# A change to a kernel

A Trainium2 kernel in raw Bass. Each change is traced through the code before it is run; then its result is given, and at the end why.

## The inputs

The reference program's inputs, by name, type and shape:

~~~text
x: float32 [4, 512, 512]
ctx_512: float32 [4, 512, 128]
g_xattn: float32 [2]
g_ffn: float32 [2]
L0_xattn_W_k: float32 [128, 128]
L0_xattn_b_k: float32 [128]
L0_xattn_ln_gamma: float32 [512]
L0_xattn_ln_beta: float32 [512]
L0_ffn_gate_w: float32 [8, 512]
L0_ffn_gate_up_proj: float32 [8, 384, 512]
L0_ffn_down_proj: float32 [8, 512, 192]
L0_ffn_shared_gate_w: float32 [1024, 512]
L0_ffn_shared_up_w: float32 [1024, 512]
L0_ffn_shared_down_w: float32 [512, 1024]
L0_ffn_shared_expert_gate_w: float32 [1, 512]
L1_xattn_Wc: float32 [512, 512]
L1_xattn_bc: float32 [512]
L1_ffn_gate_w: float32 [16, 512]
L1_ffn_gate_b: float32 [16]
L1_ffn_w1: float32 [16, 352, 512]
L1_ffn_b1: float32 [16, 352]
L1_ffn_w2: float32 [16, 512, 352]
L1_ffn_b2: float32 [16, 512]
L1_ffn_w3: float32 [16, 352, 512]
L1_ffn_b3: float32 [16, 352]
L1_ffn_ws1: float32 [704, 512]
L1_ffn_bs1: float32 [704]
L1_ffn_ws2: float32 [512, 704]
L1_ffn_bs2: float32 [512]
L1_ffn_ws3: float32 [704, 512]
L1_ffn_bs3: float32 [704]
~~~

## The kernel

This version passes the check below. Parts that the changes do not touch are left out, as marked.

~~~python
from contextlib import ExitStack
import numpy as np
import concourse.bass as bass
from concourse import mybir
F32 = mybir.dt.float32
F32R = mybir.dt.float32r
BF16 = mybir.dt.bfloat16
F16 = mybir.dt.float16
ALU = mybir.AluOpType
ACT = mybir.ActivationFunctionType
AX = mybir.AxisListType
P = 128
B, S, D = 4, 512, 512
NT = B * S // P
TB = S // P
KD = D // P
DC = 128
HEADS, GROUPS, HD = 16, 4, 32
HPG = HEADS // GROUPS
LN_EPS = 1e-5
# ... lines 21 to 32 stand in the diff
def flt(ap):
    return ap.bitcast(F32)
def build(nc, a):
    x_d = a["x"].rearrange("b (t p) d -> p (b t) d", p=P)
    out_d = a["out"].rearrange("b (t p) d -> p (b t) d", p=P)
    with ExitStack() as ctx:
        def sb(stack, name, shape, dt=F32):
            return stack.enter_context(nc.sbuf_tensor(name, shape, dt))
# ... lines 41 to 80 stand in the diff
        for layer in range(2):
            if layer == 1:
                cross_attention_1(nc, a, sb, locals())
            mixture(nc, a, sb, locals(), layer)
def cross_attention_0(nc, a, sb, g):
    x, ident, gates, eps, xn, ps = (g[k] for k in ("x", "ident", "gates", "eps", "xn", "ps"))
    with ExitStack() as ctx:
# ... lines 88 to 108 left out
        rden = sb(ctx, "a0_rden", [P, TB])
# ... lines 110 to 121 stand in the diff
            @block.sync
# ... lines 123 to 129 stand in the diff
                sp.dma_start(bk[:], a["a0_b"]).then_inc(par_in, 16)
                sp.dma_start(gamma[:], a["a0_gamma"].to_broadcast([P, S])).then_inc(par_in, 16)
                sp.dma_start(beta[:], a["a0_beta"].to_broadcast([P, S])).then_inc(par_in, 16)
                sp.dma_start(graw[:, 0:2], a["g_xattn"].to_broadcast([P, 2])).then_inc(par_in, 16)
                sp.dma_start(graw[:, 2:4], a["g_ffn"].to_broadcast([P, 2])).then_inc(par_in, 16)
            PARAMS = 16 * 8
            @block.gpsimd
            def _(pool):
# ... lines 138 to 143 stand in the diff
                act.wait_ge(kvT_mm, b + 1)
                act.wait_ge(sim_ready, TB * b + TB)
                act.activation(kvT[:], ps[:, 4, :], ACT.Identity, bias=bk[:, 0:1]).then_inc(kvT_ready, 1)
                act.wait_ge(kv_tr, b + 1)
                act.copy(kv[:].rearrange("p t d -> p (t d)"), ps[:, 5, :]).then_inc(kv_ready, 1)
                act.wait_ge(xn_read, TB * b + 2 * TB)
# ... lines 150 to 153 left out
            def finish_scalar(act, b):
                act.wait_ge(svar, b + 1)
                act.activation(s_dev[:], v_raw[:], ACT.Sqrt, scale=1.0 / S, bias=eps[:, 1:2]).then_inc(sdev_ready, 1)
                for t in range(TB):
                    act.wait_ge(nmx_ready, TB * b + t + 1)
                    act.activation(y[:, t, :], y[:, t, :], ACT.Exp, bias=nmx[:, t:t + 1],
# ... lines 160 to 171 stand in the diff
                finish_scalar(act, B - 1)
            @block.tensor
            def _(pe):
                pe.sem_inc(xn_read, TB)
                pe.sem_inc(sim_ready, TB)
                pe.wait_ge(par_in, PARAMS)
                with pe.Fori(0, B) as b:
# ... lines 179 to 190 left out
                    for k in range(KD):
                        mm = pe.matmul(ps[:, 4, :], kv[:, k, :], pT[:, k, :], start=(k == 0), stop=(k == KD - 1))
                    mm.then_inc(oT_mm, 1)
# ... lines 194 to 197 left out
                                  stop=True).then_inc(sim_ready, 1)
# ... lines 199 to 206 stand in the diff
                    for t in range(TB):
                        dve.wait_ge(sim_ready, TB * b + TB + t + 1)
                        dve.bn_stats(st[:, t, :], ps[:, t, :]).then_inc(st_done, 1)
# ... lines 210 to 249 left out
def cross_attention_1(nc, a, sb, g):
    x, ident, gates, rstd, nbias, ps = (g[k] for k in ("x", "ident", "gates", "rstd", "nbias", "ps"))
    UNITS = B * GROUPS
    VC = 3 * HD + 1
    A_BANK, PV_BANK, MISC = 4, 6, 7
    CUT = 256
    with ExitStack() as ctx:
        qs = sb(ctx, "a1_qs", [P, HEADS, S], F32R)
        ks = sb(ctx, "a1_ks", [P, GROUPS, S], F32R)
        kraw = sb(ctx, "a1_kraw", [3 * HD, 2, S])
# ... lines 260 to 262 left out
        vraw = sb(ctx, "a1_vraw", [P, NT, DC])
        vres = sb(ctx, "a1_vres", [P, TB, DC])
        v3 = sb(ctx, "a1_v3", [P, NT, GROUPS, VC + 1], BF16)
# ... lines 266 to 278 left out
        def sem(name):
            return ctx.enter_context(nc.semaphore("a1_" + name))
        par_in, zero_set = sem("par_in"), sem("zero")
        v_in = sem("v_in")
        k_in, strips_in, m_in = ([sem(f"{n}{i}") for i in range(2)] for n in ("k_in", "strips_in", "m_in"))
        xc_free, scaled, xc_ready, q_tr, qhi_ready, qlo_ready = (
            sem(n) for n in ("xc_free", "scaled", "xc", "q_tr", "qhi", "qlo"))
        khi_ready, klo_ready, v_step, v_ready = sem("khi"), sem("klo"), sem("v_step"), sem("v")
# ... lines 287 to 291 left out
        o_tr, oT_ready, wc_done, wc_used, x_new = (sem(n) for n in ("o_tr", "oT", "wc", "wc_used", "x_new"))
# ... lines 293 to 295 left out
        def turn(u, grp):
            return (u - grp % 2) // 2 + 1
# ... lines 298 to 317 left out
        with nc.Block() as block:
# ... lines 319 to 358 left out
            def prepare_pool(pool, u, grp, b):
                wait(pool, q_tr, u - 1)
                pool.sem_inc(xc_free, 1)
                wide = [P, TB, P]
                pool.tensor_tensor(xc[:, grp % 2, :, :].rearrange("p t (d q) -> p t d q", q=HPG),
                                   x[:, bass.ds(TB * b, TB), P * grp:P * grp + P]
                                   .rearrange("p t (q d) -> p t d q", q=HPG),
                                   rstd[:, bass.ds(TB * b, TB)].unsqueeze(2).unsqueeze(3)
                                   .to_broadcast([P, TB, HD, HPG]),
                                   ALU.mult).then_inc(scaled, 1)
                pool.wait_ge(scaled, u + 1)
                pool.sem_inc(xc_free, 1)
                pool.tensor_tensor(xc[:, grp % 2, :, :], xc[:, grp % 2, :, :],
                                   nbias[:, bass.ds(TB * b, TB)].unsqueeze(2).to_broadcast(wide),
                                   ALU.add).then_inc(xc_ready, 1)
# ... lines 374 to 378 left out
            def values_pool(pool, b):
                rows = slice(TB * b, TB * b + TB)
                raw = vraw[:, rows, :].rearrange("p t (g d) -> p t g d", g=GROUPS)
                res = vres[:].rearrange("p t (g d) -> p t g d", g=GROUPS)
                hi, mid, lo = (v3[:, rows, :, HD * i:HD * i + HD] for i in range(3))
                pool.wait_ge(v_in, 16 * B)
                if b > 0:
                    pool.wait_ge(v_ready, b)
                pool.tensor_copy(hi, raw).then_inc(v_step, 1)
                pool.wait_ge(v_step, 3 * b + 1)
                pool.tensor_tensor(res, raw, hi, ALU.subtract).then_inc(v_step, 1)
                pool.wait_ge(v_step, 3 * b + 2)
                pool.tensor_copy(mid, res).then_inc(v_step, 1)
                pool.wait_ge(v_step, 3 * b + 3)
# ... lines 393 to 415 stand in the diff
                        n = 8 * u + j
# ... lines 417 to 419 left out
                        pool.tensor_tensor(l, e, h, ALU.subtract).then_inc(lo_pool, 1)
                        if j == 5 and has_columns:
                            b3 = (0 if wc_batch is None else wc_batch + 1) + (grp + 3) // GROUPS
                            prepare_pool(pool, u + 3, (grp + 3) % GROUPS, b3)
                        if j == 1 and has_prepare:
# ... lines 425 to 434 stand in the diff
                act.wait_ge(max_tr, u + 1)
                wait(act, m_in[grp % 2], 32 * (turn(u, grp) - 1))
                act.copy(mhi[:, grp % 2, :], ps[0:HPG * TB, MISC, 0:P]).then_inc(mhi_ready, 1)
            def turn_scalar(act, b, k):
                act.wait_ge(o_tr, GROUPS * b + k + 1)
# ... lines 440 to 446 stand in the diff
                def unit(u, grp, has_prepare, has_maxima, wc_batch):
                    b = 0 if wc_batch is None else wc_batch + 1
                    for j in range(8):
# ... lines 450 to 456 left out
                        act.activation(ehi[:, j % 4, :, :], ps[:, 2 * (j % 2):2 * (j % 2) + 2, :],
# ... lines 458 to 463 stand in the diff
                            maxima_scalar(act, u + 1, (grp + 1) % GROUPS)
                batches(act, unit)
                turn_scalar(act, B - 1, GROUPS - 1)
            def prepare_tensor(pe, u, grp):
                pe.wait_ge(xc_ready, u + 1)
                for t in range(TB):
                    mm = pe.transpose(ps[:, MISC, P * t:P * t + P], xc[:, grp % 2, t, :], ident[:])
                mm.then_inc(q_tr, 1)
            def raw_tensor(pe, u, grp, steps):
                for n in steps:
                    q, t = n // TB, n % TB
                    if n == 0:
                        pe.wait_ge(strips_in[grp % 2], 48 * turn(u, grp))
                        pe.wait_ge(klo_ready, u + 1)
                    wait(pe, max_done, 16 * u + n - 1)
                    pe.matmul(ps[:, A_BANK + n % 2, :], qs[0:3 * HD, HPG * grp + q, P * t:P * t + P],
                              ks[0:3 * HD, grp, :], start=True, stop=True).then_inc(raw_ready, 1)
            def maxima_tensor(pe, u, grp):
                pe.wait_ge(max_done, 16 * u + 16)
                pe.transpose(ps[0:HPG * TB, MISC, 0:P], nmax[:, grp % 2, :], ident[:]).then_inc(max_tr, 1)
            def scores_tensor(pe, u, grp, j):
                n = 8 * u + j
                if j == 0:
                    pe.wait_ge(m_in[grp % 2], 32 * turn(u, grp))
# ... lines 488 to 495 stand in the diff
                if j % 2 == 0:
# ... lines 497 to 499 left out
                for t in range(TB):
                    for i in range(2):
                        for part in (ehi, elo):
                            mm = pe.matmul(ps[:, PV_BANK, P * t:P * t + VC], part[:, j % 4, i, P * t:P * t + P],
# ... lines 504 to 514 left out
            def wc_tensor(pe, b, t, ks=range(GROUPS)):
                if ks[0] == 0:
                    pe.wait_ge(oT_ready, GROUPS * b + GROUPS)
                for k in ks:
                    mm = pe.matmul(ps[:, MISC, :], oT[:, t, k, :], wcT[:, k, :], start=(k == 0),
                                   stop=(k == GROUPS - 1))
                if ks[-1] == GROUPS - 1:
# ... lines 522 to 528 stand in the diff
                prepare_tensor(pe, 1, 1)
# ... lines 530 to 537 stand in the diff
                        pe.wait_ge(oT_ready, GROUPS * b + number + 1)
                    else:
                        pe.wait_ge(wc_used, TB * b + number + 1)
                def unit(u, grp, has_prepare, has_maxima, wc_batch):
                    b = 0 if wc_batch is None else wc_batch + 1
                    for j in range(8):
                        if j < 7:
                            scores_tensor(pe, u, grp, j + 1)
                        raw_tensor(pe, *ahead(u, grp, j, has_prepare, has_maxima))
                        if j > 0:
                            pv_tensor(pe, u, grp, j - 1, b)
                        elif grp > 0:
# ... lines 550 to 555 stand in the diff
                            else:
# ... lines 557 to 575 left out
                        if started:
                            kind, jb, number = started
                            if kind == "turn" and j % 2 == 0:
# ... lines 579 to 586 stand in the diff
                turn_tensor(pe, B - 1, GROUPS - 1)
# ... lines 588 to 622 left out
            def wc_vector(dve, b, t):
                n = TB * b + t
                dve.wait_ge(wc_done, n + 1)
                wait(dve, x_new, n)
                dve.tensor_tensor(t_out[:], ps[:, MISC, :], bc[:], ALU.add).then_inc(wc_used, 1)
                dve.wait_ge(wc_used, n + 1)
                dve.scalar_tensor_tensor(out=x[:, bass.ds(n, 1), :], in0=t_out[:], scalar=gates[:, 1:2],
# ... lines 630 to 636 stand in the diff
                maxima_vector(dve, 0, 0, range(16))
# ... lines 638 to 674 left out
def mixture(nc, a, sb, g, layer):
    x, ident, gates, xn, ps = (g[k] for k in ("x", "ident", "gates", "xn", "ps"))
    cfg = MOE[layer]
    E, K, NG, SLOTS, BIASED = cfg["E"], cfg["K"], cfg["gates"], cfg["slots"], cfg["biased"]
    PAIRS = cfg["pairs"]
    tag = f"f{layer}_"
    tanh_g = gates[:, 2 + layer:3 + layer]
    w_d = a[tag + "w"]
    W13, W2 = 2 * KD * P, D
    EC = STRIPS * SLOTS
    with ExitStack() as ctx:
        xhi = sb(ctx, tag + "xhi", [P, KD, NT * P], F32R)
        xlo = sb(ctx, tag + "xlo", [P, KD, NT * P], F32R)
        comb = sb(ctx, tag + "comb", [P, SLOTS, NT * P])
        wraw = sb(ctx, tag + "wraw", [P, 2, W13 + W2])
        if BIASED:
# ... lines 691 to 696 stand in the diff
            gw = sb(pre, tag + "gw", [P, KD, P])
            gwhi = sb(pre, tag + "gwhi", [P, KD, P], F32R)
            gwlo = sb(pre, tag + "gwlo", [P, KD, P], F32R)
            lgT = sb(pre, tag + "lgT", [P, S])
# ... lines 701 to 707 stand in the diff
            eq = sb(pre, tag + "eq", [P, TB, E, E], BF16)
            tri = sb(pre, tag + "tri", [P, E, E])
# ... lines 710 to 718 stand in the diff
                    psem[name] = pre.enter_context(nc.semaphore(tag + "p_" + name))
                return psem[name]
            par_in, gw_zero = s("par"), s("gw_zero")
            xn_ready, xn_read, hi_ready, lo_ready = s("xn"), s("xn_read"), s("hi"), s("lo")
            gwhi_ready, gwlo_ready = s("gwhi"), s("gwlo")
# ... lines 724 to 732 stand in the diff
                    sp.dma_start(gw[:], a[tag + "gateT"].rearrange("(k p) e -> p k e", p=P)).then_inc(par_in, 16)
                    sp.dma_start(tri[:], a[f"tri{E}"].rearrange("(o a) b -> o a b", o=1)
# ... lines 735 to 753 stand in the diff
                            act.wait_ge(xn_read, TB * b + 2 * TB)
                            for k in range(KD):
                                act.copy(xhi[:, k, bass.ds(S * b, S)], ps[:, 4 * u + k, :]).then_inc(hi_ready, 1)
                    with act.Fori(0, B) as b:
                        act.wait_ge(lgT_mm, b + 1)
                        act.copy(lgT[:], ps[:, 0, :]).then_inc(lgT_ready, 1)
                    act.wait_ge(shifted, 1)
                    act.activation(pr[:], lg[:, :, 0:E], ACT.Exp).then_inc(exp_done, 1)
                    if layer == 0:
                        act.activation(red[:], lg[:, :, E], ACT.Exp, scale=-1.0).then_inc(exp_done, 1)
                    with act.Fori(0, NT // 2) as i:
                        for u in range(2):
                            T = 2 * i + u
                            act.wait_ge(cwx_tr, T + 1)
                            act.copy(comb[:, :, bass.ds(P * T, P)],
# ... lines 769 to 776 stand in the diff
                    with pe.Fori(0, B // 2) as i:
                        for u in range(2):
                            b = 2 * i + u
                            pe.wait_ge(lo_ready, KD * b + KD)
                            for t in range(TB):
                                pe.wait_ge(xn_ready, TB * b + t + 1)
                                for k in range(KD):
                                    mm = pe.transpose(ps[:, 4 * u + k, P * t:P * t + P],
# ... lines 785 to 801 left out
                    with pe.Fori(0, NT // 2) as i:
                        for u in range(2):
                            T = 2 * i + u
                            pe.wait_ge(cwx_ready, T + 1)
                            pe.wait_ge(comb_ready, T + 1)
                            for q in range(SLOTS):
                                mm = pe.transpose(ps[:, u, P * q:P * q + P],
                                                  cwx[:, u, STRIPS * q:STRIPS * q + STRIPS, :]
# ... lines 810 to 834 stand in the diff
                        for u in range(2):
                            b = 2 * i + u
                            for k in range(KD):
                                dve.wait_ge(hi_ready, KD * b + k + 1)
                                dve.tensor_tensor(xlo[:, k, bass.ds(S * b, S)], ps[:, 4 * u + k, :],
                                                  flt(xhi[:, k, bass.ds(S * b, S)]),
                                                  ALU.subtract).then_inc(lo_ready, 1)
                    with dve.Fori(0, B) as b:
                        dve.wait_ge(lg_tr, b + 1)
                        dve.tensor_copy(lg[:, bass.ds(TB * b, TB), :],
                                        ps[:, 1, :].rearrange("p (t e) -> p t e", t=TB)[:, :, 0:NG]
                                        ).then_inc(lg_ready, 1)
                    dve.wait_ge(lg_ready, B + 1)
                    wide = [P, NT, E]
                    link(dve.tensor_reduce(red[:], lg[:, :, 0:E], AX.X, ALU.max))
                    dve.tensor_tensor(lg[:, :, 0:E], lg[:, :, 0:E], red[:].unsqueeze(2).to_broadcast(wide),
                                      ALU.subtract).then_inc(shifted, 1)
                    dve.wait_ge(exp_done, 2 if layer == 0 else 1)
                    if layer == 0:
# ... lines 854 to 861 stand in the diff
                    sel = pr
                    if BIASED:
                        link(dve.tensor_tensor(bi[:], pr[:], gb[:].unsqueeze(1).to_broadcast(wide), ALU.add))
# ... lines 865 to 875 left out
                    link(dve.scalar_tensor_tensor(out=cw[:, :, 0:E], in0=rank[:], scalar=float(K), in1=pr[:],
                                                  op0=ALU.is_lt, op1=ALU.mult))
                    if layer == 0:
                        link(dve.tensor_reduce(red[:], cw[:, :, 0:E], AX.X, ALU.add))
# ... lines 880 to 901 stand in the diff
    tag = f"f{layer}_"
    tanh_g = gates[:, 2 + layer:3 + layer]
    w_d = a[tag + "w"]
    W13 = 2 * KD * P
# ... lines 906 to 909 left out
    hid = sb(ctx, tag + "hid", [P, 2, S])
# ... lines 911 to 914 left out
        bias_ready = sem("bias")
    w13hi_ready, w13_ready, w2hi_ready, w2_ready = sem("w13hi"), sem("w13"), sem("w2hi"), sem("w2")
    raw_free = [sem("raw_free0"), sem("raw_free1")]
    gate_mm, up_mm, silu_done, comb_done, act_done = (
        sem(n) for n in ("gate_mm", "up_mm", "silu", "combined", "act"))
# ... lines 920 to 924 left out
        for n, slots in cfg["loops"]:
# ... lines 926 to 928 left out
    with nc.Block() as block:
# ... lines 930 to 971 left out
        def _(pool):
            for p0, n_pairs, slots, c0 in loops():
                with pool.Fori(0, n_pairs) as i:
                    p = i + p0
                    for h in range(2):
                        pool.wait_ge(w13hi_ready, 2 * p + h + 1)
                        pool.tensor_tensor(w13lo[:, h, :, :, :].rearrange("p w k m -> p (w k m)"),
                                           wraw[:, h, 0:W13],
                                           flt(w13hi[:, h, :, :, :].rearrange("p w k m -> p (w k m)")),
                                           ALU.subtract).then_inc(w13_ready, 1)
                    for t in range(B):
# ... lines 983 to 990 stand in the diff
                                pool.wait_ge(w2hi_ready, 2 * p + h + 1)
                                pool.tensor_tensor(w2lo[:, h, :], wraw[:, h, W13:W13 + D], flt(w2hi[:, h, :]),
                                                   ALU.subtract).then_inc(w2_ready, 1)
                                pool.wait_ge(w2_ready, 2 * p + h + 1)
                                pool.sem_inc(raw_free[h], 1)
# ... lines 996 to 1043 left out
        def _(pe):
# ... lines 1045 to 1060 left out
            def down(p, t):
# ... lines 1062 to 1065 left out
                for c in range(TB):
# ... lines 1067 to 1073 left out
                    mm.then_inc(down_mm, 1)
            for p0, n_pairs, slots, c0 in loops():
                with pe.Fori(0, n_pairs) as i:
                    for what in ORDER:
                        (up if what[0] == "U" else down)(i + p0, int(what[1]))
def strip_chunks(w, e0, n_blocks):
# ... lines 1080 to 1097 stand in the diff
    from concourse import mybir as _mybir
    from concourse.bass_utils import run_bass_kernel_spmd as _run
# ... lines 1100 to 1107 stand in the diff
        "a1_wcT": v["L1_xattn_Wc"].T, "a1_bc": v["L1_xattn_bc"].reshape(1, D),
        "ident": _np.eye(P, dtype=_np.float32),
        "tri8": _np.tril(_np.ones((8, 8), _np.float32), -1),
        "tri16": _np.tril(_np.ones((16, 16), _np.float32), -1),
    }
    f0, f1 = MOE
    gu = v["L0_ffn_gate_up_proj"]
# ... lines 1115 to 1129 stand in the diff
        w = _np.concatenate(ws).T
        full[:, :w.shape[1]] = w
        return full
# ... lines 1133 to 1145 left out
~~~

## The check

Each version is built for the chip and then run in the instruction-level simulator with its race detector on. The run must end, and the outputs must be finite and agree with the reference within bounds. A version can fail by a data race, a semaphore race, a deadlock, NaN or inf, wrong values, a read of memory that it has not written, or a refusal by the build. The simulator fills memory that was never written with NaN and refuses most reads of bytes that still belong to an earlier tile.

## Change 1, to the kernel above

~~~diff
--- before.py
+++ after.py
@@ -21,12 +21,13 @@
 SIM_EPS = 1e-6
 SIM_SCALE = float(S) ** -0.5
 ATT_SCALE = float(HD) ** -0.5
+BIAS_ROW = 64
 STRIPS = 4
 MOE = [
     dict(E=8, K=2, H=192, HS=1024, gates=9, slots=3, biased=False,
          loops=[(6, (0, 1)), (4, (2, 2))]),
     dict(E=16, K=6, H=352, HS=704, gates=16, slots=4, biased=True,
-         loops=[(11, (0, 1)), (11, (2, 3)), (3, None)]),
+         loops=[(11, (0, 1)), (11, (2, 3)), (2, None), (1, (None, "last"))]),
 ]
 for m in MOE:
     m["pairs"] = sum(n for n, _ in m["loops"])
@@ -41,40 +42,45 @@
         x = sb(ctx, "x_res", [P, NT, D])
         ident = sb(ctx, "ident", [P, P])
         gates = sb(ctx, "gates", [P, 4])
+        stats = sb(ctx, "stats", [P, NT, 6])
         eps = sb(ctx, "eps", [P, 2])
-        stats = sb(ctx, "stats", [P, NT, 6])
-        msum = sb(ctx, "msum", [P, NT])
-        mdif = sb(ctx, "mdif", [P, NT])
-        vraw = sb(ctx, "vraw", [P, NT])
-        std = sb(ctx, "std", [P, NT])
+        msum = sb(ctx, "msum", [P, TB])
+        mdif = sb(ctx, "mdif", [P, TB])
+        vraw = sb(ctx, "vraw", [P, TB])
+        std = sb(ctx, "std", [P, TB])
+        inv = sb(ctx, "inv", [P, TB])
         rstd = sb(ctx, "rstd", [P, NT])
         nbias = sb(ctx, "nbias", [P, NT])
         xn = sb(ctx, "xn", [P, TB, D])
         ps = ctx.enter_context(nc.psum_tensor("ps", [P, 8, 512], F32))
         s_stats, s_small, s_var, s_std, s_ln = (
             ctx.enter_context(nc.semaphore(n)) for n in ("ln_stats", "ln_small", "ln_var", "ln_std", "ln_ready"))
-        def row_stats_vector(dve, nth):
-            with dve.Fori(0, NT) as t:
-                dve.bn_stats(stats[:, t, :], x[:, t, :]).then_inc(s_stats, 1)
-            dve.wait_ge(s_stats, NT * (nth + 1))
-            dve.tensor_tensor(msum[:], stats[:, :, 1], stats[:, :, 4], ALU.add)
-            dve.tensor_tensor(mdif[:], stats[:, :, 1], stats[:, :, 4], ALU.subtract)
-            dve.tensor_tensor(vraw[:], stats[:, :, 2], stats[:, :, 5], ALU.add).then_inc(s_small, 1)
-            dve.wait_ge(s_small, 3 * nth + 1)
+        def row_stats(dve, nth, b):
+            n = B * nth + b
+            at = bass.ds(TB * b, TB)
+            for t in range(TB):
+                dve.bn_stats(stats[:, bass.ds(TB * b + t, 1), :], x[:, bass.ds(TB * b + t, 1), :]).then_inc(s_stats, 1)
+            dve.wait_ge(s_stats, TB * n + TB)
+            dve.tensor_tensor(msum[:], stats[:, at, 1], stats[:, at, 4], ALU.add)
+            dve.tensor_tensor(mdif[:], stats[:, at, 1], stats[:, at, 4], ALU.subtract)
+            dve.tensor_tensor(vraw[:], stats[:, at, 2], stats[:, at, 5], ALU.add).then_inc(s_small, 1)
+            dve.wait_ge(s_small, 3 * n + 1)
             dve.tensor_tensor(mdif[:], mdif[:], mdif[:], ALU.mult).then_inc(s_small, 1)
-            dve.wait_ge(s_small, 3 * nth + 2)
+            dve.wait_ge(s_small, 3 * n + 2)
             dve.scalar_tensor_tensor(out=vraw[:], in0=mdif[:], scalar=D / 4.0, in1=vraw[:],
                                      op0=ALU.mult, op1=ALU.add).then_inc(s_var, 1)
-            dve.wait_ge(s_std, nth + 1)
-            dve.reciprocal(rstd[:], std[:]).then_inc(s_small, 1)
-            dve.wait_ge(s_small, 3 * nth + 3)
-            dve.scalar_tensor_tensor(out=nbias[:], in0=msum[:], scalar=-0.5, in1=rstd[:],
+            dve.wait_ge(s_std, n + 1)
+            dve.reciprocal(inv[:], std[:]).then_inc(s_small, 1)
+            dve.wait_ge(s_small, 3 * n + 3)
+            dve.tensor_scalar(rstd[:, at], inv[:], 1.0, None, ALU.mult)
+            dve.scalar_tensor_tensor(out=nbias[:, at], in0=msum[:], scalar=-0.5, in1=inv[:],
                                      op0=ALU.mult, op1=ALU.mult).then_inc(s_ln, 1)
-        def row_stats_scalar(act, nth):
-            act.wait_ge(s_var, nth + 1)
+            dve.wait_ge(s_ln, n + 1)
+        def deviation(act, nth, b):
+            act.wait_ge(s_var, B * nth + b + 1)
             act.activation(std[:], vraw[:], ACT.Sqrt, scale=1.0 / D, bias=eps[:, 0:1]).then_inc(s_std, 1)
         def normalise(act, t, T, nth, s_xn):
-            act.wait_ge(s_ln, nth + 1)
+            act.wait_ge(s_ln, B * nth + 1)
             act.activation(xn[:, t, :], x[:, T, :], ACT.Identity, scale=rstd[:, bass.ds(T, 1)],
                            bias=nbias[:, bass.ds(T, 1)]).then_inc(s_xn, 1)
         cross_attention_0(nc, a, sb, locals())
@@ -110,12 +116,13 @@
         coef = sb(ctx, "a0_coef", [P, TB])
         def sem(name):
             return ctx.enter_context(nc.semaphore("a0_" + name))
-        x_in, par_in, eps_set = sem("x_in"), sem("par_in"), sem("eps_set")
+        x_in, par_in = [sem(f"x_in{b}") for b in range(B)], sem("par_in")
         gates_ready, gamma_done = sem("gates"), sem("gamma_done")
         xn_ready, xn_read = sem("xn"), sem("xn_read")
         kvT_mm, kvT_ready, kv_tr, kv_ready = sem("kvT_mm"), sem("kvT"), sem("kv_tr"), sem("kv")
         pT_ready, oT_mm, oT_ready = sem("pT"), sem("oT_mm"), sem("oT")
         sim_ready, sim_used = sem("sim"), sem("sim_used")
+        eps_set = sem("eps_set")
         st_done, chain, svar, sdev_ready = sem("st"), sem("chain"), sem("svar"), sem("sdev")
         scaled, nmx_ready, exp_done, x_new = sem("scaled"), sem("nmx"), sem("exp"), sem("x_new")
         with nc.Block() as block:
@@ -123,7 +130,7 @@
             def _(sp):
                 for b in range(B):
                     sp.dma_start(x[:, TB * b:TB * b + TB, :],
-                                 g["x_d"][:, TB * b:TB * b + TB, :]).then_inc(x_in, 16)
+                                 g["x_d"][:, TB * b:TB * b + TB, :]).then_inc(x_in[b], 16)
                 sp.dma_start(ident[:], a["ident"]).then_inc(par_in, 16)
                 sp.dma_start(wkT[:], a["a0_wT"]).then_inc(par_in, 16)
                 sp.dma_start(ctxT[:], a["ctxT"].rearrange("b d s -> d b s")).then_inc(par_in, 16)
@@ -138,6 +145,7 @@
                 pool.memset(eps[:, 0:1], LN_EPS)
                 pool.memset(eps[:, 1:2], SIM_EPS).then_inc(eps_set, 1)
             def prepare_scalar(act, b):
+                act.wait_ge(g["s_ln"], b + 1)
                 for t in range(TB):
                     act.wait_ge(xn_read, TB * b + t + 1)
                     g["normalise"](act, t, TB * b + t, 0, xn_ready)
@@ -160,12 +168,13 @@
                                    accum_out=den[:, t:t + 1]).then_inc(exp_done, 1)
             @block.scalar
             def _(act):
+                act.wait_ge(eps_set, 1)
+                g["deviation"](act, 0, 0)
                 act.wait_ge(par_in, PARAMS)
-                act.wait_ge(eps_set, 1)
                 act.activation(gates[:], graw[:], ACT.Tanh).then_inc(gates_ready, 1)
-                g["row_stats_scalar"](act, 0)
-                act.wait_ge(g["s_ln"], 1)
                 prepare_scalar(act, 0)
+                for b in range(1, B):
+                    g["deviation"](act, 0, b)
                 with act.Fori(0, B - 1) as b:
                     prepare_scalar(act, b + 1)
                     finish_scalar(act, b)
@@ -199,8 +208,9 @@
             @block.vector
             def _(dve):
                 dve.sem_inc(sim_used, TB)
-                dve.wait_ge(x_in, 16 * B)
-                g["row_stats_vector"](dve, 0)
+                for b in range(B):
+                    dve.wait_ge(x_in[b], 16)
+                    g["row_stats"](dve, 0, b)
                 dve.wait_ge(par_in, PARAMS)
                 dve.wait_ge(gates_ready, 1)
                 with dve.Fori(0, B) as b:
@@ -393,23 +403,19 @@
                 pool.tensor_tensor(lo, res, mid, ALU.subtract).then_inc(v_ready, 1)
             @block.gpsimd
             def _(pool):
-                pool.memset(flt(qs[3 * HD:P, :, :]), 0.0)
-                pool.memset(flt(ks[3 * HD:P, :, :]), 0.0).then_inc(zero_set, 1)
+                pool.memset(flt(ks[3 * HD:3 * HD + 2, :, :]), 1.0).then_inc(zero_set, 1)
                 pool.wait_ge(zero_set, 1)
-                pool.memset(flt(ks[3 * HD:3 * HD + 2, :, :]), 1.0).then_inc(zero_set, 1)
+                pool.memset(v3[:, :, :, 3 * HD:3 * HD + 2], 1.0).then_inc(zero_set, 1)
                 pool.wait_ge(zero_set, 2)
-                pool.memset(v3[:, :, :, 3 * HD:3 * HD + 2], 1.0).then_inc(zero_set, 1)
-                pool.wait_ge(zero_set, 3)
-                values_pool(pool, 0)
-                pool.wait_ge(g["s_ln"], 3)
-                prepare_pool(pool, 0, 0, 0)
-                prepare_pool(pool, 1, 1, 0)
-                pool.wait_ge(xc_ready, 2)
                 keys_pool(pool, 0, 0)
                 keys_pool(pool, 1, 1)
-                prepare_pool(pool, 2, 2, 0)
+                values_pool(pool, 0)
+                pool.wait_ge(g["s_ln"], 2 * B + 1)
+                for u in range(3):
+                    prepare_pool(pool, u, u, 0)
                 for b in range(1, B):
                     values_pool(pool, b)
+                pool.wait_ge(g["s_ln"], 2 * B + B)
                 def unit(u, grp, has_prepare, has_maxima, wc_batch):
                     has_columns = has_prepare and not (isinstance(u, int) and u + 3 == UNITS)
                     for j in range(8):
@@ -425,10 +431,11 @@
                             pool.wait_ge(lo_pool, n + 1)
                             keys_pool(pool, u + 2, (grp + 2) % GROUPS)
                 batches(pool, unit)
+            def keys_scalar(act, u, grp):
+                act.wait_ge(k_in[grp % 2], 48 * turn(u, grp))
+                act.copy(ks[0:3 * HD, grp, :], kraw[:, grp % 2, :]).then_inc(khi_ready, 1)
             def prepare_scalar(act, u, grp):
-                act.wait_ge(k_in[grp % 2], 48 * turn(u, grp))
                 act.wait_ge(q_tr, u + 1)
-                act.copy(ks[0:3 * HD, grp, :], kraw[:, grp % 2, :]).then_inc(khi_ready, 1)
                 wait(act, strips_in[grp % 2], 48 * (turn(u, grp) - 1))
                 act.mul(qhi[:, grp % 2, :], ps[:, MISC, :], ATT_SCALE).then_inc(qhi_ready, 1)
             def maxima_scalar(act, u, grp):
@@ -440,7 +447,10 @@
                 act.copy(oT[:, :, k, :], ps[:, MISC, :].rearrange("p (t s) -> p t s", t=TB)).then_inc(oT_ready, 1)
             @block.scalar
             def _(act):
-                g["row_stats_scalar"](act, 2)
+                keys_scalar(act, 0, 0)
+                keys_scalar(act, 1, 1)
+                for b in range(B):
+                    g["deviation"](act, 2, b)
                 prepare_scalar(act, 0, 0)
                 prepare_scalar(act, 1, 1)
                 maxima_scalar(act, 0, 0)
@@ -458,6 +468,8 @@
                                        ACT.Exp).then_inc(exp_done, 1)
                         if j in (3, 7) and job(grp, j - 1, b) and job(grp, j - 1, b)[0] == "turn":
                             turn_scalar(act, *job(grp, j - 1, b)[1:])
+                        if j == 0 and has_prepare:
+                            keys_scalar(act, u + 2, (grp + 2) % GROUPS)
                         if j == 1 and has_prepare:
                             prepare_scalar(act, u + 2, (grp + 2) % GROUPS)
                         if j == 5 and has_maxima:
@@ -488,8 +500,8 @@
                 wait(pe, exp_done, n - 1)
                 for i in range(2):
                     c = 2 * (j % 2) + i
-                    mm = pe.matmul(ps[:, 2 * (j % 2) + i, :], ks[:, grp, P * c:P * c + P],
-                                   qs[:, HPG * grp + j // 2, :], start=True, stop=True)
+                    mm = pe.matmul(ps[:, 2 * (j % 2) + i, :], ks[0:3 * HD + 2, grp, P * c:P * c + P],
+                                   qs[0:3 * HD + 2, HPG * grp + j // 2, :], start=True, stop=True)
                 mm.then_inc(sc_ready, 1)
             def pv_tensor(pe, u, grp, j, b):
                 n = 8 * u + j
@@ -522,7 +534,7 @@
                     mm.then_inc(wc_done, 1)
             @block.tensor
             def _(pe):
-                pe.wait_ge(zero_set, 3)
+                pe.wait_ge(zero_set, 2)
                 pe.wait_ge(par_in, 32)
                 prepare_tensor(pe, 0, 0)
                 pe.wait_ge(qlo_ready, 1)
@@ -530,8 +542,9 @@
                 raw_tensor(pe, 0, 0, range(16))
                 pe.wait_ge(qlo_ready, 2)
                 maxima_tensor(pe, 0, 0)
-                raw_tensor(pe, 1, 1, range(8))
+                raw_tensor(pe, 1, 1, range(2))
                 scores_tensor(pe, 0, 0, 0)
+                raw_tensor(pe, 1, 1, range(2, 8))
                 pe.wait_ge(v_ready, B)
                 def job_read(pe, kind, b, number):
                     if kind == "turn":
@@ -550,6 +563,8 @@
                             pv_tensor(pe, u - 1, grp - 1, 7, b)
                         elif wc_batch is not None:
                             pv_tensor(pe, u - 1, GROUPS - 1, 7, b - 1)
+                        if j == 7 and has_maxima:
+                            scores_tensor(pe, u + 1, (grp + 1) % GROUPS, 0)
                         if j == 0 and has_prepare:
                             if last_job(grp, b):
                                 job_read(pe, *last_job(grp, b))
@@ -579,8 +594,6 @@
                                 turn_tensor(pe, jb, number)
                             if kind == "tile":
                                 wc_tensor(pe, jb, number, range(2 * (j % 2), 2 * (j % 2) + 2))
-                        if j == 7 and has_maxima:
-                            scores_tensor(pe, u + 1, (grp + 1) % GROUPS, 0)
                 batches(pe, unit)
                 pv_tensor(pe, UNITS - 1, GROUPS - 1, 7, B - 1)
                 pe.wait_ge(oT_ready, GROUPS * B - 1)
@@ -630,7 +643,8 @@
                                          in1=x[:, bass.ds(n, 1), :], op0=ALU.mult, op1=ALU.add).then_inc(x_new, 1)
             @block.vector
             def _(dve):
-                g["row_stats_vector"](dve, 2)
+                with dve.Fori(0, B) as b:
+                    g["row_stats"](dve, 2, b)
                 dve.wait_ge(par_in, 32)
                 prepare_vector(dve, 0, 0)
                 prepare_vector(dve, 1, 1)
@@ -691,6 +705,7 @@
             b13 = sb(ctx, tag + "b13", [P, 2, 2 * PAIRS])
         def sem(name):
             return ctx.enter_context(nc.semaphore(tag + name))
+        last_comb = xn[:].rearrange("p t d -> p (t d)")
         raw_in = [sem("raw_in0"), sem("raw_in1")]
         bias_in = sem("bias_in")
         with ExitStack() as pre:
@@ -701,7 +716,7 @@
             lg = sb(pre, tag + "lg", [P, NT, NG])
             pr = sb(pre, tag + "pr", [P, NT, E])
             bi = sb(pre, tag + "bi", [P, NT, E])
-            cw = sb(pre, tag + "cw", [P, NT, max(EC, 17)])
+            cw = sb(pre, tag + "cw", [P, NT, EC])
             red = sb(pre, tag + "red", [P, NT])
             rank = sb(pre, tag + "rank", [P, NT, E])
             gt = sb(pre, tag + "gt", [P, TB, E, E], BF16)
@@ -710,9 +725,7 @@
             cwx = sb(pre, tag + "cwx", [P, 2, EC, 32])
             if BIASED:
                 gb = sb(pre, tag + "gb", [P, E])
-                b2 = sb(pre, tag + "b2", [E + 1, D])
-                cwT = sb(pre, tag + "cwT", [E + 1, 2, P])
-                cwx1 = sb(pre, tag + "cwx1", [P, 2, E + 1])
+                cwx1 = sb(pre, tag + "cwx1", [P, 2, P])
             psem = {}
             def s(name):
                 if name not in psem:
@@ -724,9 +737,8 @@
             lgT_mm, lgT_ready, lg_tr, lg_ready = s("lgT_mm"), s("lgT"), s("lg_tr"), s("lg")
             chain, shifted, exp_done, cw_ready = s("chain"), s("shifted"), s("exp"), s("cw")
             cwx_ready, cwx_tr, comb_ready = s("cwx"), s("cwx_tr"), s("comb")
-            cwT_tr, cwT_ready, b2_mm, b2_used = s("cwT_tr"), s("cwT"), s("b2_mm"), s("b2_used")
-            x_new = s("x_new")
-            PARAMS = 16 * (4 if BIASED else 2)
+            ones_set, last_tr, last_ready = s("ones"), s("last_tr"), s("last")
+            PARAMS = 16 * (3 if BIASED else 2)
             with nc.Block() as block:
                 @block.sync
                 def _(sp):
@@ -735,19 +747,18 @@
                                  .to_broadcast([P, E, E])).then_inc(par_in, 16)
                     if BIASED:
                         sp.dma_start(gb[:], a[tag + "gb"].to_broadcast([P, E])).then_inc(par_in, 16)
-                        sp.dma_start(b2[:], a[tag + "b2"]).then_inc(par_in, 16)
                         sp.dma_start(b13[:], a[tag + "b13"]).then_inc(bias_in, 16)
                     for h in range(2):
                         sp.dma_start(wraw[:, h, :], w_d[h, :, :]).then_inc(raw_in[h], 16)
                 @block.scalar
                 def _(act):
-                    g["row_stats_scalar"](act, 2 * layer + 1)
                     act.wait_ge(par_in, PARAMS)
                     act.copy(gwhi[:], gw[:]).then_inc(gwhi_ready, 1)
-                    act.wait_ge(g["s_ln"], 2 * layer + 2)
                     with act.Fori(0, B // 2) as i:
                         for u in range(2):
                             b = 2 * i + u
+                            g["deviation"](act, 2 * layer + 1, b)
+                            act.wait_ge(g["s_ln"], B * (2 * layer + 1) + b + 1)
                             for t in range(TB):
                                 act.wait_ge(xn_read, TB * b + t + 1)
                                 g["normalise"](act, t, TB * b + t, 2 * layer + 1, xn_ready)
@@ -769,8 +780,8 @@
                                      ps[:, u, 0:SLOTS * P].rearrange("p (s n) -> p s n", s=SLOTS)
                                      ).then_inc(comb_ready, 1)
                             if BIASED:
-                                act.wait_ge(cwT_tr, T + 1)
-                                act.copy(cwT[:, u, :], ps[0:E + 1, 2 + u, 0:P]).then_inc(cwT_ready, 1)
+                                act.wait_ge(last_tr, T + 1)
+                                act.copy(last_comb[:, bass.ds(P * T, P)], ps[:, 2 + u, 0:P]).then_inc(last_ready, 1)
                 @block.tensor
                 def _(pe):
                     pe.sem_inc(xn_read, TB)
@@ -810,25 +821,26 @@
                                                   .rearrange("p e r -> p (e r)"), ident[:])
                             mm.then_inc(cwx_tr, 1)
                             if BIASED:
-                                pe.transpose(ps[0:E + 1, 2 + u, 0:P], cwx1[:, u, :], ident[:]).then_inc(cwT_tr, 1)
-                                pe.wait_ge(cwT_ready, T + 1)
-                                pe.wait_ge(b2_used, T + 1)
-                                pe.matmul(ps[:, 4 + u, :], cwT[:, u, :], b2[:], start=True,
-                                          stop=True).then_inc(b2_mm, 1)
+                                pe.wait_ge(last_ready, T + 1)
+                                pe.transpose(ps[:, 2 + u, 0:P], cwx1[:, u, :], ident[:]).then_inc(last_tr, 1)
                 @block.gpsimd
                 def _(pool):
                     pool.sem_inc(comb_ready, 2)
+                    if BIASED:
+                        pool.sem_inc(last_ready, 2)
+                        pool.memset(cwx1[:, :, 0:BIAS_ROW + E + 1], 1.0)
+                        pool.memset(cwx1[:, :, BIAS_ROW + E + 1:P], 0.0).then_inc(ones_set, 1)
                 @block.vector
                 def _(dve):
                     dve.sem_inc(lo_ready, 2 * KD)
                     dve.sem_inc(lg_ready, 1)
-                    dve.sem_inc(b2_used, 2)
                     count = [0]
                     def link(ins):
                         count[0] += 1
                         ins.then_inc(chain, 1)
                         dve.wait_ge(chain, count[0])
-                    g["row_stats_vector"](dve, 2 * layer + 1)
+                    with dve.Fori(0, B) as b:
+                        g["row_stats"](dve, 2 * layer + 1, b)
                     dve.wait_ge(gwhi_ready, 1)
                     dve.tensor_tensor(gwlo[:], gw[:], flt(gwhi[:]), ALU.subtract).then_inc(gwlo_ready, 1)
                     with dve.Fori(0, B // 2) as i:
@@ -854,8 +866,6 @@
                         link(dve.tensor_scalar(red[:], red[:], 1.0, None, ALU.add))
                         link(dve.reciprocal(red[:], red[:]))
                         link(dve.tensor_copy(cw[:, :, E:E + 4], red[:].unsqueeze(2).to_broadcast([P, NT, 4])))
-                    else:
-                        link(dve.memset(cw[:, :, E:E + 1], 1.0))
                     link(dve.tensor_reduce(red[:], pr[:], AX.X, ALU.add))
                     link(dve.reciprocal(red[:], red[:]))
                     link(dve.tensor_tensor(pr[:], pr[:], red[:].unsqueeze(2).to_broadcast(wide), ALU.mult))
@@ -880,22 +890,19 @@
                         link(dve.reciprocal(red[:], red[:]))
                         link(dve.tensor_tensor(cw[:, :, 0:E], cw[:, :, 0:E],
                                                red[:].unsqueeze(2).to_broadcast(wide), ALU.mult))
+                    if BIASED:
+                        dve.wait_ge(ones_set, 1)
                     with dve.Fori(0, NT // 2) as i:
                         for u in range(2):
                             T = 2 * i + u
                             dve.wait_ge(comb_ready, T + 1)
                             if BIASED:
-                                dve.wait_ge(b2_used, T + 1)
-                                dve.tensor_copy(cwx1[:, u, :], cw[:, T, 0:E + 1])
+                                dve.wait_ge(last_ready, T + 1)
+                                dve.tensor_copy(cwx1[:, u, BIAS_ROW:BIAS_ROW + E], cw[:, T, 0:E])
                             dve.tensor_copy(cwx[:, u, :, :], cw[:, T, 0:EC].unsqueeze(2).to_broadcast([P, EC, 32])
                                             ).then_inc(cwx_ready, 1)
-                            if BIASED:
-                                dve.wait_ge(b2_mm, T + 1)
-                                dve.scalar_tensor_tensor(out=x[:, T, :], in0=ps[:, 4 + u, :], scalar=tanh_g,
-                                                         in1=x[:, T, :], op0=ALU.mult,
-                                                         op1=ALU.add).then_inc(b2_used, 1)
-        experts(nc, a, sb, g, layer, ctx, sem, xhi, xlo, comb, wraw, b13 if BIASED else None, raw_in, bias_in)
-def experts(nc, a, sb, g, layer, ctx, sem, xhi, xlo, comb, wraw, b13, raw_in, bias_in):
+        experts(nc, a, sb, g, layer, ctx, sem, xhi, xlo, comb, wraw, b13 if BIASED else None, raw_in, bias_in, last_comb)
+def experts(nc, a, sb, g, layer, ctx, sem, xhi, xlo, comb, wraw, b13, raw_in, bias_in, last_comb):
     x, gates, ps = (g[k] for k in ("x", "gates", "ps"))
     cfg = MOE[layer]
     BIASED, PAIRS = cfg["biased"], cfg["pairs"]
@@ -983,8 +990,11 @@
                         if slots is not None:
                             for h in range(2):
                                 pool.wait_ge(silu_done, 2 * B * p + 2 * t + h + 1)
-                                pool.tensor_tensor(hid[:, h, :], hid[:, h, :],
-                                                   comb[:, slots[h], S * t:S * t + S],
+                                if slots[h] is None:
+                                    pool.sem_inc(comb_done, 1)
+                                    continue
+                                tile = last_comb if slots[h] == "last" else comb[:, slots[h], :]
+                                pool.tensor_tensor(hid[:, h, :], hid[:, h, :], tile[:, S * t:S * t + S],
                                                    ALU.mult).then_inc(comb_done, 1)
                         if t == 0:
                             for h in range(2):
@@ -1080,18 +1090,21 @@
     cols = w.shape[2]
     part = w[e0:e0 + 8].reshape(2, STRIPS, n_blocks, 32, cols)
     return part.transpose(2, 0, 1, 3, 4).reshape(2 * n_blocks, P, cols)
-def plain_chunks(w, chunks):
+def plain_chunks(w, chunks, last_rows=None):
     full = np.zeros((chunks * P, w.shape[1]), w.dtype)
     full[:w.shape[0]] = w
+    if last_rows is not None:
+        at = (chunks - 1) * P + BIAS_ROW
+        full[at:at + last_rows.shape[0]] = last_rows
     return full.reshape(chunks, P, w.shape[1])
-def pack(w1, w3, w2, s1, s3, s2, n_blocks, shared_chunks):
-    def rows(w, sh):
+def pack(w1, w3, w2, s1, s3, s2, n_blocks, shared_chunks, b2=None):
+    def rows(w, sh, last_rows=None):
         parts = [strip_chunks(w, e0, n_blocks) for e0 in range(0, w.shape[0], 8)]
-        return np.concatenate(parts + [plain_chunks(sh, shared_chunks)])
+        return np.concatenate(parts + [plain_chunks(sh, shared_chunks, last_rows)])
     def flip(r):
         c = r.shape[0]
         return r.transpose(0, 2, 1).reshape(c, KD, P, P).transpose(0, 2, 1, 3).reshape(c, P, KD * P)
-    return np.concatenate([flip(rows(w1, s1)), flip(rows(w3, s3)), rows(w2.transpose(0, 2, 1), s2.T)], axis=2)
+    return np.concatenate([flip(rows(w1, s1)), flip(rows(w3, s3)), rows(w2.transpose(0, 2, 1), s2.T, b2)], axis=2)
 def kernel(**inputs):
     import numpy as _np
     import concourse.bacc as _bacc
@@ -1100,8 +1113,6 @@
     v = {k: _np.asarray(w) for k, w in inputs.items()}
     arrays = {
         "x": v["x"], "ctx_512": v["ctx_512"], "ctxT": v["ctx_512"].transpose(0, 2, 1),
-        "v_units": v["ctx_512"].reshape(B, TB, P, GROUPS, HD).transpose(0, 3, 2, 1, 4)
-                               .reshape(B * GROUPS, P, TB, HD),
         "g_xattn": v["g_xattn"].reshape(1, 2), "g_ffn": v["g_ffn"].reshape(1, 2),
         "a0_wT": v["L0_xattn_W_k"].T, "a0_b": v["L0_xattn_b_k"].reshape(P, 1),
         "a0_gamma": v["L0_xattn_ln_gamma"].reshape(1, S), "a0_beta": v["L0_xattn_ln_beta"].reshape(1, S),
@@ -1115,15 +1126,16 @@
     H0 = f0["H"]
     arrays["f0_w"] = pack(gu[:, :H0], gu[:, H0:], v["L0_ffn_down_proj"], v["L0_ffn_shared_gate_w"],
                           v["L0_ffn_shared_up_w"], v["L0_ffn_shared_down_w"], H0 // 32, f0["HS"] // P)
-    shared_chunks = 2 * f1["loops"][-1][0]
+    shared_chunks = -(-f1["HS"] // P)
     arrays["f1_w"] = pack(v["L1_ffn_w1"], v["L1_ffn_w3"], v["L1_ffn_w2"], v["L1_ffn_ws1"],
-                          v["L1_ffn_ws3"], v["L1_ffn_ws2"], f1["H"] // 32, shared_chunks)
-    def bias(e, s):
+                          v["L1_ffn_ws3"], v["L1_ffn_ws2"], f1["H"] // 32, shared_chunks,
+                          _np.concatenate([v["L1_ffn_b2"], v["L1_ffn_bs2"][None]]))
+    def bias(e, s, one):
         parts = [strip_chunks(e[:, :, None], e0, f1["H"] // 32) for e0 in range(0, e.shape[0], 8)]
-        return _np.concatenate(parts + [plain_chunks(s[:, None], shared_chunks)])[:, :, 0].T
-    arrays["f1_b13"] = _np.stack([bias(v["L1_ffn_b1"], v["L1_ffn_bs1"]),
-                                  bias(v["L1_ffn_b3"], v["L1_ffn_bs3"])], axis=1)
-    arrays["f1_b2"] = _np.concatenate([v["L1_ffn_b2"], v["L1_ffn_bs2"][None]])
+        return _np.concatenate(parts + [plain_chunks(s[:, None], shared_chunks,
+                                                     _np.full((f1["E"] + 1, 1), one, s.dtype))])[:, :, 0].T
+    arrays["f1_b13"] = _np.stack([bias(v["L1_ffn_b1"], v["L1_ffn_bs1"], 64.0),
+                                  bias(v["L1_ffn_b3"], v["L1_ffn_bs3"], 1.0 / 64)], axis=1)
     arrays["f1_gb"] = v["L1_ffn_gate_b"].reshape(1, 16)
     def gate_columns(*ws):
         full = _np.zeros((D, P), _np.float32)
~~~

### Trace

1. Hunks in order.
- Constants: `BIAS_ROW = 64`; layer 1 loops end `(2, None), (1, (None, "last"))`.
- Row statistics: per batch, with small `msum, mdif, vraw, std, inv` [P, 4]; `s_var`, `s_std`, `s_ln` count batches.
- a0: `x_in` becomes four semaphores, `eps_set` is waited first, `deviation` calls are interleaved.
- a1 pool: zero memsets dropped, `zero_set` ends at 2, keys come before values.
- a1 scalar: `keys_scalar` split out. a1 tensor: scores use 98 rows; `scores_tensor(u+1, ..., 0)` moves earlier.
- Mixture: `b2` path removed, `cwx1` becomes [P, 2, 128], `last_comb` is a view of `xn`, new semaphores `ones`, `last_tr`, `last`.
- Experts pool: a slot of None does `sem_inc(comb_done, 1)`; "last" multiplies by `last_comb`.
- Host: bias rows packed into the last shared chunk.

2. Do the statistics counts fit? For n = 0, `s_stats` reaches 4 and the wait is 4; `s_small` is 1, 2, 3 against `3 * n + 1..3`. For n = 5 the waits are 24 and 16, 17, 18. The last, n = 15, waits 64 and 46, 47, 48. Three `s_small` increments per batch match.

3. Are the shared small buffers overwritten early? The next `vraw` write follows `wait_ge(s_std, n + 1)`, so ScalarE has read it. `std` is rewritten only after `s_var` n+2, which follows the wait for `inv`. `msum` and `inv` are protected by `dve.wait_ge(s_ln, n + 1)`. Closed by those three waits.

4. Are `s_ln` targets right? nth = 0 gives 1..4, nth = 1 gives 5..8, nth = 2 gives 9..12, nth = 3 gives 13..16. a1 waits `2 * B + 1` = 9 for batch 0, then 12. The mixture waits `B * (2 * layer + 1) + b + 1`, 5..8 and 13..16. They match.

5. Can a0 deadlock, with VectorE in batch 1 waiting on `s_std` while ScalarE is in `prepare_scalar(act, 0)`? Its printed waits need TensorE only: `xn_read` starts at 4, `sim_ready` starts at 4, `sim_used` was raised before the statistics. Lines 150-153 are left out. The printed waits show no cycle.

6. Does anything read the unwritten rows of `qs`, `ks`? Scores read rows 0:98. `ks` rows 96:98 are set to 1.0; `qs` rows 96:98 are not printed as written, but `m_in` is waited for 32, two DMAs, before scores. Rows 98:128 are no longer read, and raw uses 0:96. A hidden waiter on `zero_set` cannot be checked.

7. Does `keys_scalar(u + 2)` at j = 0 overwrite `ks[:, grp]` of unit u-2 too soon? It comes after the exponential of unit u, j = 0, whose scores TensorE finished after all matmuls of u-2; the Trainium skill's TensorE page states matmuls complete in program order. The exponential's own wait is left out, but it must consume those scores. The first two calls depend on `k_in` DMAs whose issue lines are left out.

8. Pool start in a1: `prepare_pool(pool, 2, 2, 0)` rewrites `xc[0]` after `wait(pool, q_tr, 1)`. TensorE signals that after reading `xc[0]`. The dropped `xc_ready` wait protected no buffer visible here.

9. Moved scores at j = 7: it waits `exp_done` 8u+7, the exponential of j = 6, and banks 0 and 1 were last used there. Turn jobs run on even j, so ScalarE's j = 7 turn does not need a later TensorE step. No printed cycle.

10. `last_comb`: 4 × 512 = 2048 columns equals 16 × 128. ScalarE writes it after `last_tr`, issued by TensorE after every transpose of `xn`. For T = 0, 1 `last_ready` is 2, admitting both slots; T = 15 waits 16, and 2 + 14 increments have come. `cwx1` columns 0:81 are 1, 81:128 are 0, and 64:80 take `cw` after `ones_set`. `cw` of width 16 suffices; layer 0 needs 8 + 4 = 12.

11. Bias mathematics: 704 rows give 6 chunks; the last holds 64 real rows, then 17 at 64:81. silu(64) = 64 and 64 × 1/64 = 1, so those rows carry `cw` and 1 against `b2` and `bs2`. Pair 24's h = 1 is the last chunk. Values agree.

12. Pair numbering: a combining loop now follows a None loop. Waits on `comb_done` are left out, as is the computation of `c0`; whether the offset accounts for two skipped pairs is not decided here.

13. What orders increments of `comb_done` in the last loop? For each t: `wait_ge(silu_done, ...)` for h = 0, then `pool.sem_inc(comb_done, 1)`; for h = 1 a wait, then the `tensor_tensor` with `.then_inc(comb_done, 1)`. The first fires from the sequencer, the second on completion. The Trainium skill's PSUM page says that a sequencer instruction waits only for earlier ones to be dispatched, so its increment can come while the engine still works.

14. Trips, with base V. t = 0: `sem_inc` gives V+1, the multiply gives V+2. The t = 0 branch then waits `w2_ready` on a later Pool subtraction, so its multiply is over before t = 1. t = 1: V+3 by `sem_inc`, the multiply on `hid[:, 1, :]` is to give V+4. No Pool wait on completion follows. t = 2: `wait_ge(silu_done, 2 * B * p + 5)`, then `sem_inc`. If it passes while the t = 1 multiply runs, V+4 comes from the wrong increment, and a consumer of t = 1, h = 1 can take an uncombined `hid`. t = 3 has the same gap.

15. Does `silu_done` for (2, 0) imply that multiply is finished? `hid` is [P, 2, S], so (2, 0) reuses the h = 0 half, freed by the consumer of (1, 0). Nothing printed makes it depend on (1, 1). The exact ScalarE wait is left out. By contrast, the old `sem_inc(raw_free[h], 1)` stands behind `wait_ge(w2_ready, ...)` on its own producer; the new one has no such wait. In the former loops every `comb_done` increment was on completion of a Pool instruction in one stream, which this mix ends.

16. Weighing: statistics, scores, `last_comb` and the packing hold. The fault expected first is two increments of `comb_done` with no order between them, at t = 2 of the last pair. A count too high through `c0` would stop the run instead, but no printed line shows it. The forecast is a semaphore race, with doubt left because the waits on `comb_done` are unseen.

Verdict before the run: it fails with a semaphore race (chance of passing: 38 in 100).

### Result

The version deadlocked.

~~~text
DeadlockException: Deadlock detected!
simulate(): machine quiescent with 6 timeline(s) still parked — deadlock:
  Core 0: ACT waits for PE, PE waits for DVE, DVE waits for ACT.
  The program has branches, so an instruction said to be still to come may never run.
  Core 0: ACT is stuck at I-13364 (FusedRegOps, just before kernel.py:767): f0_p_xn_read (Sem138) is 12 and must be >= 16. PE I-832 (Matmult, kernel.py:795) adds 1 on each pass of its loop, and PE is stuck in that loop at I-827; 7 more instructions would add to it.
  Core 0: PE is stuck at I-827 (RegisterAlu, just before kernel.py:795): f0_p_lo (Sem140) is 8 and must be >= 12. DVE I-1119 (TensorTensor, kernel.py:851) would add 1, but comes 13 instructions after I-1090, where DVE is stuck; 7 more instructions would add to it.
  Core 0: DVE is stuck at I-1090 (Reciprocal, kernel.py:73): ln_std (Sem103) is 7 and must be >= 8. ACT I-555 (Activation, kernel.py:81) adds 1 on each pass of its loop, and ACT is stuck in that loop at I-13364; 7 more instructions would add to it.
  Core 0: SP is stuck at I-1339 (EventSemaphore, just after kernel.py:752): barrier_Pool_Activation_PE_DVE_SP_release (Sem97) is 0 and must be >= 1. PL I-1342 (EventSemaphore) would add 4, but comes 1 instruction after I-1341, where PL is stuck; 4 more instructions would add to it.
  Core 0: PL is stuck at I-1341 (EventSemaphore): barrier_Pool_Activation_PE_DVE_SP_gather (Sem96) is 1 and must be >= 4. SP I-3105 (Drain, just before kernel.py:331) would add 1, but comes 12 instructions after I-1339, where SP is stuck; 18 more instructions would add to it.
~~~

## Trying a fix

In `mixture`, ScalarE waits for `f0_p_xn_read` >= 16, which is `TB * b + 2 * TB` at b = 2, before its `xhi` copies. The count is 12, because TensorE must first transpose batch 2 and waits for `f0_p_lo` >= 12, `KD * b + KD`. That count holds only its initial 8. VectorE adds to it after `with dve.Fori(0, B) as b` has finished `row_stats` for all batches. There VectorE waits for `ln_std` >= 8, the deviation of n = 4 + 3, and holds 7. The eighth comes from `g["deviation"]` for batch 3, which the change put inside ScalarE's batch loop, behind the very wait for 16. The repair must issue all four deviations before ScalarE needs any `lo_ready` from VectorE. A separate loop ahead does this and keeps the per-batch statistics. Cross attention already has its deviations clear of such a wait: a0 contributed the first four counts, and a1 runs them before `prepare_scalar`.

~~~diff
--- before.py
+++ after.py
@@ -755,8 +755,9 @@
                     act.wait_ge(par_in, PARAMS)
                     act.copy(gwhi[:], gw[:]).then_inc(gwhi_ready, 1)
+                    with act.Fori(0, B) as b:
+                        g["deviation"](act, 2 * layer + 1, b)
                     with act.Fori(0, B // 2) as i:
                         for u in range(2):
                             b = 2 * i + u
-                            g["deviation"](act, 2 * layer + 1, b)
                             act.wait_ge(g["s_ln"], B * (2 * layer + 1) + b + 1)
                             for t in range(TB):
~~~

The four deviations now depend only on `par_in` and `s_var`, so VectorE finishes its statistics and reaches the `xlo` subtractions, which free TensorE and then ScalarE. Counts stay at four per layer, and `std` is still rewritten only after its reciprocal. No space is added. What remains is what the deadlock hid: layer 1, the bias rows, the left-out use of `c0`, and the bare `pool.sem_inc(comb_done, 1)` beside increments on completion, which may still be a semaphore race. Chance of passing: 66 in 100.

The patched version passed the check.

The run confirms that putting the four deviations ahead of the batch loop cures the deadlock; the patched version was not run on a chip. It orders more than the cycle needs: batch 0's `normalise` now follows batch 3's deviation, an overlap given up. "The repair must issue all four deviations before ScalarE needs any `lo_ready`" is too strict: by the printed waits, interleaving `row_stats` with the `xlo` subtractions would also break the cycle.

## Why change 1 failed

The rule that decides the case comes from the code and the message: an engine's wait also blocks every increment that stands behind it in that engine's queue. The original kernel had one `row_stats_scalar` before the loop, so no deviation stood behind `xn_read`. A chip would hang too; the Trainium skill's page on debugging hangs names an unsatisfiable set of semaphore waits as a cause.

The trace in hindsight. Step 4 checked only the targets of `s_ln` in the mixture ("They match"), without asking whether each increment could be reached. Step 5 put the right question, a cycle through `s_std`, but only for `cross_attention_0`. Its sentence "Its printed waits need TensorE only" is false, since `prepare_scalar` also waits for `s_ln` >= 1 from VectorE; deviation 0 stands before that wait, so it closes no cycle. No step ran the mixture's three queues together, and step 16 then said that the statistics hold, which was false.

The printed code showed the cycle, except for TensorE's `xn_read` increment, which is in lines left out and which the message places in TensorE's loop. The seed `2 * KD` admits two batches, while the new `with dve.Fori(0, B) as b:` needs the fourth deviation first. A hand run to b = 2 finds the stop.

Steps 13 to 16 forecast a race on `comb_done`. The patched version keeps `pool.sem_inc(comb_done, 1)` and the multiply as they were, and it passed with the race detector on. No such race was reported there; that pass settles nothing about the chip.

To carry over. When a change puts an increment behind another wait in its engine's queue, as when a one-time computation is split into per-batch handshakes, run all the queues together up to the first batch beyond the seeded credit (here `2 * KD`), and check that each increment can be reached, not only that its total matches the wait.
